# Dense-tap sampling on the Vector engine: the row-weighted columns move from the PSUM ring into an SBUF scratch before their reduction

A Trainium2 kernel in raw Bass, reviewed for correctness before it was run.

## The reference

~~~python
import numpy as np
import jax
import jax.numpy as jnp
def _softmax(x, axis=-1):
    return jax.nn.softmax(x, axis=axis)
def _gelu(x):
    return jax.nn.gelu(x, approximate=True)
def _silu(x):
    return jax.nn.silu(x)
def _sigmoid(x):
    return jax.nn.sigmoid(x)
def _layernorm(x, axis=-1, eps=1e-5):
    m = jnp.mean(x, axis=axis, keepdims=True)
    v = jnp.var(x, axis=axis, keepdims=True)
    return (x - m) / jnp.sqrt(v + eps)
def _scatter_add(tgt, idx, src, axis=0):
    return tgt.at[idx].add(src)
def _segment_sum(src, seg, n):
    return jax.ops.segment_sum(src, seg, n)
kernel_name = 'mk_conv_seq_d2_conv_nchw128_c274ec'
def setup_inputs(seed: int = 0):
    np.random.seed(seed)
    _w = jnp.asarray
    def _rec_inputs():
        import jax
        import jax.numpy as jnp
        _gk = jax.random.key(seed)
        x = -0.0005207 + 1.001 * jax.random.normal(jax.random.fold_in(_gk, 1), (4, 128, 64, 64), jnp.float32)
        return x
    x = _rec_inputs()
    def _L0_conv_setup():
        import jax, jax.numpy as jnp
        import numpy as np
        GROUPS = 32
        HEADS = 4
        EPS = 1e-05
        def group_norm(x, w, b):
            B, C, H, W = x.shape
            xg = x.reshape(B, GROUPS, C // GROUPS, H, W)
            mean = xg.mean(axis=(2, 3, 4), keepdims=True)
            var = xg.var(axis=(2, 3, 4), keepdims=True)
            xg = (xg - mean) * jax.lax.rsqrt(var + EPS)
            x = xg.reshape(B, C, H, W)
            return x * w[None, :, None, None] + b[None, :, None, None]
        key = jax.random.key(seed)
        ks = jax.random.split(key, 3)
        B, C, H, W = (4, 128, 64, 64)
        x = jax.random.normal(ks[0], (B, C, H, W), dtype=jnp.float32)
        norm_w = jnp.ones((C,), dtype=jnp.float32)
        norm_b = jnp.zeros((C,), dtype=jnp.float32)
        qkv_w = jax.random.normal(ks[1], (3 * C, C), dtype=jnp.float32) * (1.0 / np.sqrt(C))
        qkv_b = jnp.zeros((3 * C,), dtype=jnp.float32)
        proj_w = jax.random.normal(ks[2], (C, C), dtype=jnp.float32) * (1.0 / np.sqrt(C))
        proj_b = jnp.zeros((C,), dtype=jnp.float32)
        return {'x': x, 'norm_w': norm_w, 'norm_b': norm_b, 'qkv_w': qkv_w, 'qkv_b': qkv_b, 'proj_w': proj_w, 'proj_b': proj_b}
    _L0_conv_all = _L0_conv_setup()
    _L0_conv_in = {k: v for k, v in _L0_conv_all.items() if k in ('norm_w', 'norm_b', 'qkv_w', 'qkv_b', 'proj_w', 'proj_b', )}
    del _L0_conv_all
    def _L1_conv_setup():
        import jax, jax.numpy as jnp
        import numpy as np
        from jax import lax
        C = 128
        G = 8
        K = 3
        KK = K * K
        PAD = 1
        def conv2d(x, w, pad):
            return lax.conv_general_dilated(x, w, window_strides=(1, 1), padding=((pad, pad), (pad, pad)), dimension_numbers=('NCHW', 'OIHW', 'NCHW'))
        def deform_conv_v2(x, offset, mask, weight, bias):
            B, Cin, H, W = x.shape
            Cg = Cin // G
            off = offset.reshape(B, G, KK, 2, H, W)
            off_y, off_x = (off[:, :, :, 0], off[:, :, :, 1])
            m = mask.reshape(B, G, KK, H, W)
            kyy, kxx = jnp.meshgrid(jnp.arange(K), jnp.arange(K), indexing='ij')
            kyy = kyy.reshape(KK).astype(x.dtype)
            kxx = kxx.reshape(KK).astype(x.dtype)
            yy = jnp.arange(H, dtype=x.dtype)
            xx = jnp.arange(W, dtype=x.dtype)
            py = yy[None, None, None, :, None] - PAD + kyy[None, None, :, None, None] + off_y
            px = xx[None, None, None, None, :] - PAD + kxx[None, None, :, None, None] + off_x
            y0 = jnp.floor(py)
            x0 = jnp.floor(px)
            ly = py - y0
            lx = px - x0
            xg = x.reshape(B, G, Cg, H * W)
            def gather(yi, xi):
                valid = ((yi >= 0) & (yi <= H - 1) & (xi >= 0) & (xi <= W - 1)).astype(x.dtype)
                yc = jnp.clip(yi, 0, H - 1).astype(jnp.int32)
                xc = jnp.clip(xi, 0, W - 1).astype(jnp.int32)
                idx = (yc * W + xc).reshape(B, G, 1, KK * H * W)
                v = jnp.take_along_axis(xg, idx, axis=3).reshape(B, G, Cg, KK, H, W)
                return v * valid[:, :, None]
            val = gather(y0, x0) * ((1 - ly) * (1 - lx))[:, :, None] + gather(y0, x0 + 1) * ((1 - ly) * lx)[:, :, None] + gather(y0 + 1, x0) * (ly * (1 - lx))[:, :, None] + gather(y0 + 1, x0 + 1) * (ly * lx)[:, :, None]
            val = val * m[:, :, None]
            w = weight.reshape(-1, G, Cg, KK)
            out = jnp.einsum('bgckhw,ogck->bohw', val, w)
            return out + bias[None, :, None, None]
        key = jax.random.key(seed)
        ks = jax.random.split(key, 7)
        B, H, W = (4, 128, 128)
        feat_l = jax.random.normal(ks[0], (B, C, H, W), jnp.float32)
        feat_s = jax.random.normal(ks[1], (B, C, H // 2, W // 2), jnp.float32)
        W_off = jax.random.normal(ks[2], (C, 2 * C, 1, 1), jnp.float32) * (1.0 / np.sqrt(2 * C))
        W_om = jax.random.normal(ks[3], (G * 3 * KK, C, K, K), jnp.float32) * 0.01
        b_om = jax.random.normal(ks[4], (G * 3 * KK,), jnp.float32) * 0.01
        W_dcn = jax.random.normal(ks[5], (C, C, K, K), jnp.float32) * (1.0 / np.sqrt(C * KK))
        b_dcn = jax.random.normal(ks[6], (C,), jnp.float32) * 0.01
        return {'feat_l': feat_l, 'feat_s': feat_s, 'W_off': W_off, 'W_om': W_om, 'b_om': b_om, 'W_dcn': W_dcn, 'b_dcn': b_dcn}
    _L1_conv_all = _L1_conv_setup()
    _L1_conv_in = {k: v for k, v in _L1_conv_all.items() if k in ('feat_s', 'W_off', 'W_om', 'b_om', 'W_dcn', 'b_dcn', )}
    del _L1_conv_all
    return {
        "x": x,
        "L0_conv_norm_w": _L0_conv_in["norm_w"],
        "L0_conv_norm_b": _L0_conv_in["norm_b"],
        "L0_conv_qkv_w": _L0_conv_in["qkv_w"],
        "L0_conv_qkv_b": _L0_conv_in["qkv_b"],
        "L0_conv_proj_w": _L0_conv_in["proj_w"],
        "L0_conv_proj_b": _L0_conv_in["proj_b"],
        "L1_conv_feat_s": _L1_conv_in["feat_s"],
        "L1_conv_W_off": _L1_conv_in["W_off"],
        "L1_conv_W_om": _L1_conv_in["W_om"],
        "L1_conv_b_om": _L1_conv_in["b_om"],
        "L1_conv_W_dcn": _L1_conv_in["W_dcn"],
        "L1_conv_b_dcn": _L1_conv_in["b_dcn"],
    }
def reference(x, L0_conv_norm_w, L0_conv_norm_b, L0_conv_qkv_w, L0_conv_qkv_b, L0_conv_proj_w, L0_conv_proj_b, L1_conv_feat_s, L1_conv_W_off, L1_conv_W_om, L1_conv_b_om, L1_conv_W_dcn, L1_conv_b_dcn):
    import jax
    import jax.numpy as jnp
    def _L0_conv_ref(x, norm_w, norm_b, qkv_w, qkv_b, proj_w, proj_b):
        import jax, jax.numpy as jnp
        import numpy as np
        GROUPS = 32
        HEADS = 4
        EPS = 1e-05
        def group_norm(x, w, b):
            B, C, H, W = x.shape
            xg = x.reshape(B, GROUPS, C // GROUPS, H, W)
            mean = xg.mean(axis=(2, 3, 4), keepdims=True)
            var = xg.var(axis=(2, 3, 4), keepdims=True)
            xg = (xg - mean) * jax.lax.rsqrt(var + EPS)
            x = xg.reshape(B, C, H, W)
            return x * w[None, :, None, None] + b[None, :, None, None]
        B, C, H, W = x.shape
        hd = C // HEADS
        skip = x
        xn = group_norm(x, norm_w, norm_b)
        qkv = jnp.einsum('bchw,oc->bohw', xn, qkv_w) + qkv_b[None, :, None, None]
        q, k, v = jnp.split(qkv, 3, axis=1)
        q = q.reshape(B, HEADS, hd, H * W).transpose(0, 1, 3, 2)
        k = k.reshape(B, HEADS, hd, H * W).transpose(0, 1, 3, 2)
        v = v.reshape(B, HEADS, hd, H * W).transpose(0, 1, 3, 2)
        scale = hd ** (-0.5)
        attn = jnp.einsum('bhqd,bhkd->bhqk', q, k) * scale
        attn = jax.nn.softmax(attn, axis=-1)
        o = jnp.einsum('bhqk,bhkd->bhqd', attn, v)
        o = o.transpose(0, 1, 3, 2).reshape(B, C, H, W)
        o = jnp.einsum('bchw,oc->bohw', o, proj_w) + proj_b[None, :, None, None]
        return o + skip
    def _L1_conv_ref(feat_l, feat_s, W_off, W_om, b_om, W_dcn, b_dcn):
        import jax, jax.numpy as jnp
        import numpy as np
        from jax import lax
        C = 128
        G = 8
        K = 3
        KK = K * K
        PAD = 1
        def conv2d(x, w, pad):
            return lax.conv_general_dilated(x, w, window_strides=(1, 1), padding=((pad, pad), (pad, pad)), dimension_numbers=('NCHW', 'OIHW', 'NCHW'))
        def deform_conv_v2(x, offset, mask, weight, bias):
            B, Cin, H, W = x.shape
            Cg = Cin // G
            off = offset.reshape(B, G, KK, 2, H, W)
            off_y, off_x = (off[:, :, :, 0], off[:, :, :, 1])
            m = mask.reshape(B, G, KK, H, W)
            kyy, kxx = jnp.meshgrid(jnp.arange(K), jnp.arange(K), indexing='ij')
            kyy = kyy.reshape(KK).astype(x.dtype)
            kxx = kxx.reshape(KK).astype(x.dtype)
            yy = jnp.arange(H, dtype=x.dtype)
            xx = jnp.arange(W, dtype=x.dtype)
            py = yy[None, None, None, :, None] - PAD + kyy[None, None, :, None, None] + off_y
            px = xx[None, None, None, None, :] - PAD + kxx[None, None, :, None, None] + off_x
            y0 = jnp.floor(py)
            x0 = jnp.floor(px)
            ly = py - y0
            lx = px - x0
            xg = x.reshape(B, G, Cg, H * W)
            def gather(yi, xi):
                valid = ((yi >= 0) & (yi <= H - 1) & (xi >= 0) & (xi <= W - 1)).astype(x.dtype)
                yc = jnp.clip(yi, 0, H - 1).astype(jnp.int32)
                xc = jnp.clip(xi, 0, W - 1).astype(jnp.int32)
                idx = (yc * W + xc).reshape(B, G, 1, KK * H * W)
                v = jnp.take_along_axis(xg, idx, axis=3).reshape(B, G, Cg, KK, H, W)
                return v * valid[:, :, None]
            val = gather(y0, x0) * ((1 - ly) * (1 - lx))[:, :, None] + gather(y0, x0 + 1) * ((1 - ly) * lx)[:, :, None] + gather(y0 + 1, x0) * (ly * (1 - lx))[:, :, None] + gather(y0 + 1, x0 + 1) * (ly * lx)[:, :, None]
            val = val * m[:, :, None]
            w = weight.reshape(-1, G, Cg, KK)
            out = jnp.einsum('bgckhw,ogck->bohw', val, w)
            return out + bias[None, :, None, None]
        B, Cc, H, W = feat_l.shape
        feat_up = jax.image.resize(feat_s, (B, Cc, H, W), method='bilinear')
        offset_feat = conv2d(jnp.concatenate([feat_l, feat_up * 2], axis=1), W_off, pad=0)
        om = conv2d(offset_feat, W_om, pad=1) + b_om[None, :, None, None]
        o1, o2, mask = jnp.split(om, 3, axis=1)
        offset = jnp.concatenate([o1, o2], axis=1)
        mask = jax.nn.sigmoid(mask)
        feat_align = jax.nn.relu(deform_conv_v2(feat_up, offset, mask, W_dcn, b_dcn))
        return feat_align + feat_l
    def _gn(v, G=32, eps=1e-5):
        B_, C_, H_, W_ = v.shape
        g = v.reshape(B_, G, C_ // G, H_, W_)
        m = jnp.mean(g, axis=(2, 3, 4), keepdims=True)
        s = jnp.var(g, axis=(2, 3, 4), keepdims=True)
        return ((g - m) / jnp.sqrt(s + eps)).reshape(v.shape)
    def _ln_c(v, eps=1e-6):
        m = jnp.mean(v, axis=1, keepdims=True)
        s = jnp.var(v, axis=1, keepdims=True)
        return (v - m) / jnp.sqrt(s + eps)
    def _ln_t(v, eps=1e-5):
        m = jnp.mean(v, axis=-1, keepdims=True)
        s = jnp.var(v, axis=-1, keepdims=True)
        return (v - m) / jnp.sqrt(s + eps)
    def _to_tokens(v):
        B_, C_, H_, W_ = v.shape
        return v.reshape(B_, C_, H_ * W_).transpose(0, 2, 1)
    def _from_tokens(t, like):
        B_, C_, H_, W_ = like.shape
        return t.transpose(0, 2, 1).reshape(B_, C_, H_, W_)
    x = _L0_conv_ref(x, L0_conv_norm_w, L0_conv_norm_b, L0_conv_qkv_w, L0_conv_qkv_b, L0_conv_proj_w, L0_conv_proj_b)
    x = _L1_conv_ref(x, L1_conv_feat_s, L1_conv_W_off, L1_conv_W_om, L1_conv_b_om, L1_conv_W_dcn, L1_conv_b_dcn)
    return x
_drawn_inputs = setup_inputs
def setup_inputs(seed=0):
    import zlib
    import numpy as np
    out = dict(_drawn_inputs(seed))
    spreads = {'L0_conv_norm_w': (1.0, 0.2),
     'L0_conv_norm_b': (0.0, 0.1),
     'L0_conv_qkv_b': (0.0, 0.1),
     'L0_conv_proj_b': (0.0, 0.1)}
    factors = {'L1_conv_b_om': 8.0, 'L1_conv_b_dcn': 7.987}
    for name, (base, spread) in spreads.items():
        noise = np.random.default_rng([zlib.crc32(name.encode()), seed]).standard_normal(out[name].shape)
        drawn = base * np.exp(spread * noise) if base else spread * noise
        out[name] = jnp.asarray(drawn.astype(out[name].dtype))
    for name, factor in factors.items():
        out[name] = (out[name] * factor).astype(out[name].dtype)
    return out
~~~

## The kernel before

This version passed the check below.

Parts that the change does not touch are left out, as marked.

~~~python
import numpy as np
import concourse.bass as bass
from concourse import mybir
from contextlib import ExitStack
B, C, HEIGHT, WIDTH = 4, 128, 64, 64
N = HEIGHT * WIDTH
HEADS = 4
HD = C // HEADS
GN_GROUP = 4
GROUPS, TAPS = 8, 9
GC = C // GROUPS
SAMPLES = GROUPS * TAPS
QB = 512
SUB = QB // 128
STEPS_B = N // QB
STEPS = B * STEPS_B
KT = N // 128
PADW = WIDTH + 2
TABLE_TILES = -(-((HEIGHT + 1) * PADW) // 128)
TABLE_ROWS = TABLE_TILES * 128
FEAT_ROWS = TABLE_ROWS + PADW + 2
CORNERS = (0, 1, PADW, PADW + 1)
PATCH = len(CORNERS) * GC
OMC = 3 * SAMPLES
EPS = 1e-5
SCALE = float(HD) ** -0.5
ROUND = 12582912.0
USE_GN = 2
USE_K = N // 1024
USE_V = KT // 8
USES_KV = USE_GN + USE_K + USE_V
USE_Q = 1
USE_MAX = SUB * HEADS * (N // 1024)
USE_M = 2
USE_S = KT * 2
DENSE = 1
PICKED = TAPS - DENSE
PARTS = 4
CUTS = tuple(min(2 * part, PICKED) for part in range(PARTS + 1))
LAST_TAPS = CUTS[PARTS] - CUTS[PARTS - 1] + DENSE
USE_D = DENSE * (2 + GROUPS)
KT_TILE = KT // SUB
USES_PLAIN = USE_Q + USE_MAX + USE_M + USE_S + 1
USES_ATT = USES_PLAIN + SUB * USE_D
HALF = HEIGHT // 2
PART_ROWS = ((0, 1, 0, 1), (2, 0))
QPART_ROWS = ((0, 0, 1, 1), (0, 2))
USES_OM = SUB // 2
RUN, RESTS = 2, 3
STEP_COLS = SUB + 1
assert USES_KV % 2 == 0 and USES_PLAIN % 2 == 0 and USE_D % 2 == 0 and USES_OM % 2 == 0
assert KT_TILE == GROUPS and DENSE <= 2
DVE_KV, DVE_ATT, DVE_OM, DVE_POINTS, DVE_SAMPLE = 14, 9, 2, 11, 2
EXP_PARTS = (1, 4, 7, 10, 13, 16, 19, 22, 25, 28, 31)
def build(nc, x, fs, fpad, wq, wk, wv, wproj, woff, wom, wdcn, cols, bv, bom, ident, grp,
          base, steps, g8, out):
    f32, bf16, i32 = mybir.dt.float32, mybir.dt.bfloat16, mybir.dt.int32
    ACT, ALU, AX = mybir.ActivationFunctionType, mybir.AluOpType, mybir.AxisListType
    patches = [nc.dram_tensor(f"patches{b}", (TABLE_ROWS * GROUPS, PATCH), f32, kind="Internal").ap() for b in range(B)]
    k_parts = nc.dram_tensor("k_parts", (3, C, N), bf16, kind="Internal").ap()
    q_parts = nc.dram_tensor("q_parts", (3, C, QB), bf16, kind="Internal").ap()
    with ExitStack() as ctx:
        def sb(name, shape, dt=f32):
            return ctx.enter_context(nc.sbuf_tensor(name, shape, dt))
        def ps(name, shape):
            return ctx.enter_context(nc.psum_tensor(name, shape, f32))
        def sem(name):
            return ctx.enter_context(nc.semaphore(name))
# ... lines 69 to 74 left out
        bv_s, bom_s = sb("bv_s", [128, C]), sb("bom_s", [128, OMC])
        ident_s, ident_b, grp_s = sb("ident_s", [128, 128]), sb("ident_b", [128, 128], bf16), sb("grp_s", [128, 128])
        base_s, g8_s = sb("base_s", [128, 2 * SAMPLES]), sb("g8_s", [128, SAMPLES])
        steps_s = sb("steps_s", [128, STEPS + 1, STEP_COLS])
        ones_s = sb("ones_s", [128, HD])
        k1 = sb("k1", [128, HEADS, N], bf16)
        k2 = sb("k2", [67, HEADS, N], bf16)
        v = sb("v", [128, KT, C])
        v_bytes = v[:, :, :].rearrange("p k c -> p (k c)")
        k_made = v_bytes[:, 0:1536].bitcast(bf16).rearrange("p (a n) -> p a n", a=3)
        k_rest = v_bytes[:, 1536:2560]
        p = sb("p", [128, 4, 2, QB])
        xb = p[:, :, :, :].rearrange("p a b n -> p (a b n)")
        q_made = xb[:, 0:768].bitcast(bf16).rearrange("p (a n) -> p a n", a=3)
        q_rest = xb[:, 1024:1536]
        q1 = sb("q1", [128, HEADS, QB], bf16)
        q2 = sb("q2", [67, HEADS, QB], bf16)
        xs, fs_s, shared = sb("xs", [128, QB]), sb("fs_s", [128, QB]), sb("shared", [128, QB])
        xn = on = ofs = shared
        mx = sb("mx", [128, SUB * HEADS, 4])
        nm = sb("nm", [128, SUB * HEADS])
        m3 = sb("m3", [128, SUB * HEADS, 3], bf16)
        feat_new, feat_old = sb("feat_new", [128, QB]), sb("feat_old", [128, QB])
        gn = sb("gn", [128, 16])
        mean_c, stat2, mean_g, var_g = gn[:, 0:2], gn[:, 2:3], gn[:, 3:4], gn[:, 4:5]
        std_g, dif, gain, shift = gn[:, 5:6], gn[:, 6:7], gn[:, 7:8], gn[:, 8:9]
        bns = sb("bns", [128, STEPS_B, 6])
        patch_in, patch_out = sb("patch_in", [128, 2, 4, C]), sb("patch_out", [128, GROUPS, 4, GC])
        win = sb("win", [128, 3, 13, WIDTH])
        ROW_A, ROW_B = 0, 4
        om = sb("om", [128, SUB, OMC])
        pos, flo = sb("pos", [128, 2 * SAMPLES]), sb("flo", [128, 2 * SAMPLES])
        tmp = sb("tmp", [128, 2 * SAMPLES])
        lu = sb("lu", [128, SUB, 2, SAMPLES, 2])
        idx = sb("idx", [128, SUB, SAMPLES], i32)
        g = sb("g", [128, PARTS, 2 * GROUPS, PATCH])
        val = sb("val", [128, 2 * C])
        vt = sb("vt", [128, LAST_TAPS, 128])
        rl = sb("rl", [128, 128])
        carrier = sb("carrier", [128, 2 + PICKED * GROUPS // RUN * RESTS])
        fx = sb("fx", [128, HALF, C])
        dpos = sb("dpos", [128, SUB, 2, DENSE * GROUPS])
        hats = sb("hats", [128, DENSE * GROUPS * (128 + HEIGHT)])
        hx = hats[:, 0:DENSE * GROUPS * 128]
        hy = hats[:, DENSE * GROUPS * 128:]
        dval = sb("dval", [128, 2, DENSE * C])
        minus_x = sb("minus_x", [128, 1])
        plus_x = base_s[:, SAMPLES + 4 * GROUPS:SAMPLES + 4 * GROUPS + 1]
        ring = [ps(f"ring{i}", [128, 2, 512]) for i in range(2)]
        ps_o, ps_l = ps("ps_o", [128, 512]), ps("ps_l", [128, 512])
        ps_x = [ps(f"ps_x{i}", [128, 512]) for i in range(2)]
        turned, aligned = ps_x[0], ps_x[1][:, 0:128]
        consts_loaded, act_setup, dve_setup = sem("consts_loaded"), sem("act_setup"), sem("dve_setup")
        x_loaded, patch_copied, patch_stored = sem("x_loaded"), sem("patch_copied"), sem("patch_stored")
        patch_loaded = [sem("patch_loaded0"), sem("patch_loaded1")]
        gn_stats, std_ready, xn_ready = sem("gn_stats"), sem("std_ready"), sem("xn_ready")
        k_high, k_spilled, k_loaded = sem("k_high"), sem("k_spilled"), sem("k_loaded")
        q_spilled, q_loaded, projected, feat_ready = sem("q_spilled"), sem("q_loaded"), sem("projected"), sem("feat_ready")
        ring_full, ring_free = sem("ring_full"), [sem("ring_free0"), sem("ring_free1")]
        tile_loaded, xn_tile, q_high = sem("tile_loaded"), sem("xn_tile"), sem("q_high")
        max_ready = sem("max_ready")
        p_full, p_used, o_ready = sem("p_full"), sem("p_used"), sem("o_ready")
        win_ready, exp_ready = sem("win_ready"), sem("exp_ready")
        idx_ready = [sem(f"idx_ready{t}") for t in range(SUB)]
        gathered = [sem(f"gathered{part}") for part in range(PARTS)]
        val_ready, val_turned, vt_ready, vt_used = sem("val_ready"), sem("val_turned"), sem("vt_ready"), sem("vt_used")
        fx_loaded, hats_ready = sem("fx_loaded"), sem("hats_ready")
        relu_done, relu_used, out_stored = sem("relu_done"), sem("relu_used"), sem("out_stored")
        dve_kv, dve_att, dve_om, dve_points = sem("dve_kv"), sem("dve_att"), sem("dve_om"), sem("dve_points")
        dve_sample, dve_feats, dve_dense = sem("dve_sample"), sem("dve_feats"), sem("dve_dense")
        carrier_set, carried, rested = sem("carrier_set"), sem("carried"), sem("rested")
        block = ctx.enter_context(nc.Block())
        const_loads = [(wq_s, wq), (wk_s, wk), (wv_s, wv), (wproj_s, wproj),
                       (woff_s, woff), (wom_s, wom), (wdcn_s, wdcn), (cols_s, cols), (bv_s, bv), (bom_s, bom),
                       (ident_s, ident), (grp_s, grp), (base_s, base), (steps_s, steps), (g8_s, g8)]
        Q_LOADS = len(QPART_ROWS[0]) + len(QPART_ROWS[1])
        K_LOADS = USE_K * (len(PART_ROWS[0]) + len(PART_ROWS[1]))
        CONSTS = 16 * len(const_loads)
        def positive(value):
            return not isinstance(value, int) or value > 0
        def before_kv(b, k):
            return b * (USES_KV // 2 + STEPS_B * (USES_OM // 2)) + halves_before(b * STEPS_B) + k // 2
        def dense_tiles(s):
            if not isinstance(s, int):
                return (0, 1, 2, 3)
            return tuple(t for t in range(SUB) if s > 0 and 0 <= tile_number(s - 1, t) < STEPS * SUB)
        def halves_before(s):
            if not isinstance(s, int) or 2 <= s <= STEPS:
                return s * (USES_ATT // 2) - 5 * USE_D // 2
            if s > STEPS:
                return halves_before(STEPS) + len(dense_tiles(STEPS)) * USE_D // 2
            return s * (USES_PLAIN // 2)
        def uses_in(s):
            plain = 0 if isinstance(s, int) and s >= STEPS else USES_PLAIN
            return plain + len(dense_tiles(s)) * USE_D
        def before_att(s, b, k):
            oms = STEPS if isinstance(s, int) and s > STEPS else s
            return halves_before(s) + oms * (USES_OM // 2) + b * (USES_KV // 2) + USES_KV // 2 + k // 2
        def before_om(s, b, k):
            return halves_before(s) + uses_in(s) // 2 + b * (USES_KV // 2) + USES_KV // 2 + s * (USES_OM // 2) + k // 2
        def first_use(s, kt):
            dense, (t, j) = dense_tiles(s), divmod(kt, KT_TILE)
            behind = USE_D * sum(d < t for d in dense) + (t in dense) * (2 * DENSE * (j > 0) + DENSE * j)
            if isinstance(s, int) and s >= STEPS:
                return (s - STEPS) + behind
# ... lines 180 to 182 left out
        def score_use(s, kt, pair):
            t, j = divmod(kt, KT_TILE)
            dense = t in dense_tiles(s)
            return first_use(s, kt) + (2 * DENSE if dense and j == 0 else 0) + (2 * pair if dense else pair)
        def dense_use(s, t, j, d):
            spread = (0, 1) if isinstance(s, int) and s >= STEPS else (1, 2)
            return first_use(s, t * KT_TILE + j) + (2 * DENSE if j == 0 else 0) + spread[0] + spread[1] * d
        def part_number(s, t, part):
            return tile_number(s, t) * PARTS + part
# ... lines 192 to 194 left out
        def parts_at(s, kt):
            k = EXP_PARTS.index(kt) if kt in EXP_PARTS else len(EXP_PARTS)
            return ((k // PARTS, k % PARTS),) if k < len(EXP_PARTS) and exists(s - 1, k // PARTS) else ()
        def tile_number(s, t):
            return s * SUB + (t - 1)
        def uses_of(s, t):
            return s if t == 0 else s + 1
        def wait_slot_free(eng, before, k):
            if positive(before):
                eng.wait_ge(ring_free[k % 2], before)
        def wait_slot_read(eng, before, k):
            eng.wait_ge(ring_free[k % 2], before + 1)
        def wait_slot_full(eng, before, k):
            eng.wait_ge(ring_full, before * 2 + (k % 2 + 1))
        class InOrder:
            def __init__(self, eng, semaphore, first):
                self.eng, self.sem, self.first, self.n = eng, semaphore, first, 0
# ... lines 212 to 237 left out
        def _(sp):
# ... lines 239 to 254 left out
            def step(s, b, fresh):
                attend, _, _, late, _ = does(s)
                if attend:
# ... lines 258 to 260 left out
                    sp.dma_start(fs_s[:, :], fs[bass.ds(s, 1), :, :].rearrange("s c n -> c (s n)")).then_inc(tile_loaded, 16)
                    wait_slot_read(sp, before_att(s, b, 0), 0)
                    sp.dma_start(q_parts.rearrange("a c n -> c a n"), q_made).then_inc(q_spilled, 16)
                    sp.wait_ge(q_spilled, s * 16 + 16)
# ... lines 265 to 268 left out
                if fresh:
                    if positive(b):
                        k = dense_use(s, 0, GROUPS - 1, DENSE - 1)
                        wait_slot_full(sp, before_att(s, b, k), k)
                    for i in range(2):
                        rows = slice((i * HALF + 1) * PADW, ((i + 1) * HALF + 1) * PADW)
# ... lines 275 to 328 left out
        def _(act):
# ... lines 330 to 358 left out
            def head(s, b):
                if isinstance(s, int) and s < B:
                    for j in range(2):
                        load_patches(s, j)
                wait_slot_full(act, before_att(s, b, 0), 0)
                nc.scalar.activation(q_made[:, 0, :], ring[0][:, 0, :], ACT.Identity, bias=q_bias).then_inc(q_high, 1)
            def make_hats(s, b, t):
                for d in range(DENSE):
                    wide = hx[:, d * GROUPS * 128:(d + 1) * GROUPS * 128]
                    high = hy[:, d * GROUPS * HEIGHT:(d + 1) * GROUPS * HEIGHT]
                    k = hat_use(s, t, d, 0)
                    wait_slot_full(act, before_att(s, b, k), k)
                    nc.scalar.activation(wide, ring[k % 2][:, :, :].rearrange("p i n -> p (i n)"), ACT.Abs,
                                         bias=plus_x, scale=-1.0).then_inc(ring_free[k % 2], 1)
                    k = hat_use(s, t, d, 1)
                    wait_slot_full(act, before_att(s, b, k), k)
                    nc.scalar.activation(high, ring[k % 2][:, 0, :], ACT.Abs).then_inc(ring_free[k % 2], 1)
                for axis in range(2):
                    k = hat_use(s, t, DENSE - 1, axis)
                    wait_slot_read(act, before_att(s, b, k), k)
                nc.scalar.activation(hats[:, :], hats[:, :], ACT.Relu, bias=ones_s[:, 0:1], scale=-1.0).then_inc(hats_ready, 1)
            def exps(s, b, kt):
                if kt % KT_TILE == 0 and kt // KT_TILE in dense_tiles(s):
                    make_hats(s, b, kt // KT_TILE)
                for pair in range(2):
                    u = score_use(s, kt, pair)
                    n = 2 * kt + pair
                    wait_slot_full(act, before_att(s, b, u), u)
                    used = s * KT + (kt - 1)
                    if positive(used):
                        act.wait_ge(p_used, used)
                    nc.scalar.activation(p[:, n % 4, :, :], ring[u % 2][:, :, :], ACT.Exp, scale=SCALE)\
                        .then_inc(ring_free[u % 2], 1)
                if isinstance(s, int) and s < B:
                    for j in range(kt * TABLE_TILES // KT, (kt + 1) * TABLE_TILES // KT):
# ... lines 394 to 408 left out
            def step(s, b, fresh):
# ... lines 410 to 415 left out
                if attend:
# ... lines 417 to 423 left out
                    for t, part in parts_at(s, KT - 1):
                        sample_part(s - 1, t, part)
                    wait_slot_full(act, before_att(s, b, u), u)
                    nc.scalar.copy(ofs[:, :], ring[u % 2][:, 1, :]).then_inc(ring_free[u % 2], 1)
                else:
                    for t in dense_tiles(s):
# ... lines 430 to 443 left out
        def _(pe):
# ... lines 445 to 470 left out
            def queries(s, b):
                pe.wait_ge(xn_tile, s + 1)
                wait_slot_free(pe, before_att(s, b, 0), 0)
                mm(ring[0][:, 0, :], wq_s[:, :], xn[:, :], start=True, stop=True).then_inc(ring_full, 1)
            def scores_for_max(s, b, sub0, sub1):
                for sub in range(sub0, sub1):
                    for h in range(HEADS):
                        for c in range(4):
                            u = USE_Q + (sub * HEADS + h) * 4 + c
                            wait_slot_free(pe, before_att(s, b, u), u)
                            for i in range(2):
                                lo = (2 * c + i) * 512
# ... lines 483 to 485 left out
            def max_to_rows(s, b):
                pe.wait_ge(max_ready, s + 1)
                for k in range(USE_M):
                    u = USE_Q + USE_MAX + k
                    wait_slot_free(pe, before_att(s, b, u), u)
                    for i in range(2):
                        for h in range(HEADS):
# ... lines 493 to 495 left out
                for k in range(USE_M):
                    u = USE_Q + USE_MAX + k
                    wait_slot_read(pe, before_att(s, b, u), u)
            def scores_of_pair(s, b, kt, pair):
                u = score_use(s, kt, pair)
                wait_slot_free(pe, before_att(s, b, u), u)
                n = slice(kt * 128, (kt + 1) * 128)
                for i in range(2):
# ... lines 504 to 507 left out
            def distances(s, b, t):
                pe.wait_ge(idx_ready[t], uses_of(s - 1, t))
                for d in range(DENSE):
                    k = hat_use(s, t, d, 0)
                    wait_slot_free(pe, before_att(s, b, k), k)
                    for j in range(GROUPS):
                        at = d * GROUPS + j
# ... lines 515 to 517 left out
                    k = hat_use(s, t, d, 1)
                    wait_slot_free(pe, before_att(s, b, k), k)
                    high = ring[k % 2][:, 0, :].rearrange("p (j y) -> p j y", y=HEIGHT)
                    mm(high, ident_s[:, :], dpos[:, t, 0, d * GROUPS:(d + 1) * GROUPS].unsqueeze(2).to_broadcast([128, GROUPS, HEIGHT]),
# ... lines 522 to 524 left out
            def columns_of_group(s, b, t, j, d, fresh):
                k = dense_use(s, t, j, d)
                wait_slot_free(pe, before_att(s, b, k), k)
                if j == 0 and d == 0:
                    pe.wait_ge(hats_ready, tile_number(s - 1, t) + 1)
# ... lines 530 to 546 left out
            def weigh(s, b, kt):
                for pair in range(2):
                    u = score_use(s, kt, pair)
                    wait_slot_read(pe, before_att(s, b, u), u)
                if kt == 0 and positive(s):
                    pe.wait_ge(o_ready, s)
# ... lines 553 to 559 left out
            def project(s, b):
                u = uses_in(s) - 1
                pe.wait_ge(o_ready, s + 1)
                wait_slot_free(pe, before_att(s, b, u), u)
                mm(ring[u % 2][:, 0, :], wproj_s[:, :], on[:, :], start=True, stop=True).then_inc(projected, 1)
                pe.wait_ge(feat_ready, s + 1)
# ... lines 566 to 642 left out
        def _(dve):
            V = nc.vector
# ... lines 645 to 650 left out
            dve.wait_ge(consts_loaded, CONSTS)
            V.tensor_scalar(minus_x[:, :], plus_x, -1.0, None, ALU.mult).then_inc(dve_setup, 1)
            def split(then, src, bias, made, rest):
                then(V.scalar_tensor_tensor(rest, src, bias, made[:, 0, :], ALU.add, ALU.subtract))
                then(V.tensor_copy(made[:, 1, :], rest))
                return V.tensor_sub(made[:, 2, :], rest, made[:, 1, :])
            def prepare(b):
# ... lines 658 to 664 left out
                wait_slot_full(dve, before_kv(b, 0), 0)
                V.tensor_copy(mean_g, ring[0][:, 0, 0:1]).then_inc(ring_free[0], 1)
                wait_slot_read(dve, before_kv(b, 0), 0)
                then(V.tensor_sub(dif, mean_c[:, 0:1], mean_g))
                V.scalar_tensor_tensor(stat2, dif, dif, mean_c[:, 1:2], ALU.mult, ALU.add).then_inc(gn_stats, 1)
                wait_slot_full(dve, before_kv(b, 1), 1)
                V.tensor_copy(var_g, ring[1][:, 0, 0:1]).then_inc(ring_free[1], 1)
                wait_slot_read(dve, before_kv(b, 1), 1)
                V.tensor_scalar(var_g, var_g, EPS, None, ALU.add).then_inc(gn_stats, 1)
                dve.wait_ge(std_ready, b + 1)
                then(V.reciprocal(gain, std_g))
                then(V.tensor_mul(gain, gain, norm_w))
                then(V.tensor_mul(dif, mean_g, gain))
                then(V.tensor_sub(shift, norm_b, dif))
                V.tensor_scalar(xb, xb, gain, shift, ALU.mult, ALU.add).then_inc(xn_ready, 1)
                for c in range(USE_K):
                    u = USE_GN + c
                    dve.wait_ge(k_high, b * USE_K + c + 1)
                    split(then, ring[u % 2][:, :, :].rearrange("p i n -> p (i n)"), k_bias, k_made, k_rest)\
                        .then_inc(ring_free[u % 2], 1)
                    wait_slot_read(dve, before_kv(b, u), u)
                dve.wait_ge(k_spilled, b * (16 * USE_K) + 16 * USE_K)
                for c in range(USE_V):
                    u = USE_GN + USE_K + c
                    wait_slot_full(dve, before_kv(b, u), u)
                    V.tensor_tensor(v[:, 8 * c:8 * c + 8, :], ring[u % 2][:, :, :].rearrange("p i (k n) -> p (i k) n", n=128),
                                    bv_s[:, :].unsqueeze(1).to_broadcast([128, 8, 128]), ALU.add).then_inc(ring_free[u % 2], 1)
                assert then.n == DVE_KV, then.n
            def queries(s, b, then):
                dve.wait_ge(tile_loaded, s * 32 + 32)
                V.tensor_scalar(xn[:, :], xs[:, :], gain, shift, ALU.mult, ALU.add).then_inc(xn_tile, 1)
                dve.wait_ge(q_high, s + 1)
                split(then, ring[0][:, 0, :], q_bias, q_made, q_rest).then_inc(ring_free[0], 1)
            def maxima(s, b, sub0, sub1):
                for n in range(sub0 * HEADS, sub1 * HEADS):
                    for c in range(4):
                        u = USE_Q + n * 4 + c
                        wait_slot_full(dve, before_att(s, b, u), u)
                        V.tensor_reduce(mx[:, n, c:c + 1], ring[u % 2][:, :, :], AX.XY, ALU.max).then_inc(ring_free[u % 2], 1)
            def split_max(s, b, then):
                for u in (USE_Q + USE_MAX - 2, USE_Q + USE_MAX - 1):
                    wait_slot_read(dve, before_att(s, b, u), u)
                then(V.tensor_reduce(nm[:, :], mx[:, :, :], AX.X, ALU.max, negate=True))
                for part in range(2):
# ... lines 709 to 711 left out
                for k in range(USE_M):
                    u = USE_Q + USE_MAX + k
                    wait_slot_full(dve, before_att(s, b, u), u)
                    for i in range(2):
                        sub = 2 * k + i
                        last = V.tensor_copy(q2[64:67, :, sub * 128:(sub + 1) * 128],
                                             ring[u % 2][64:67, i, :].rearrange("p (h n) -> p h n", h=HEADS))
                    last.then_inc(ring_free[u % 2], 1)
            def project(s, b, then):
                dve.wait_ge(p_used, s * KT + KT)
                then(V.reciprocal(on[:, :], ps_l[:, :]))
                V.tensor_mul(on[:, :], ps_o[:, :], on[:, :]).then_inc(o_ready, 1)
            def new_features(s, b):
                u = uses_in(s) - 1
                dve.wait_ge(projected, s + 1)
                V.scalar_tensor_tensor(feat_new[:, :], ring[u % 2][:, 0, :], proj_b, xs[:, :], ALU.add, ALU.add)\
                    .then_inc(feat_ready, 1)
                wait_slot_read(dve, before_att(s, b, u), u)
            columns = ((slice(1, WIDTH), slice(0, WIDTH - 1)), (slice(0, WIDTH), slice(0, WIDTH)),
                       (slice(0, WIDTH - 1), slice(1, WIDTH)))
            def shift_window(s, then):
                last_row = win[:, :, ROW_B + 8, :]
                V.tensor_copy(win[:, :, ROW_A:ROW_A + 3, :], win[:, :, ROW_B + 6:ROW_B + 9, :])
                then(V.tensor_scalar(win[:, :, ROW_B, :], last_row, edge(s), None, ALU.mult))
            def edge(s):
                return steps_s[:, bass.ds(s, 1), SUB:SUB + 1].rearrange("p s c -> p (s c)")
            def fill_window(s):
                rows = ofs[:, :].rearrange("p (r w) -> p r w", w=WIDTH)
                for d, (to, of) in enumerate(columns):
                    if not isinstance(s, int) or s < STEPS:
                        V.tensor_copy(win[:, d, ROW_B + 1:ROW_B + 9, to], rows[:, :, of])
                    last = V.tensor_scalar(win[:, d, ROW_A + 3, to], ofs[:, of], edge(s), None, ALU.mult)
                last.then_inc(win_ready, 1)
            def offsets_out(s, b, then):
                fill_window(s)
                for k in range(om_uses(s)):
                    wait_slot_full(dve, before_om(s, b, k), k)
                    V.tensor_tensor(om[:, 2 * k:2 * k + 2, :], ring[k % 2][:, :, 0:OMC],
                                    bom_s[:, :].unsqueeze(1).to_broadcast([128, 2, OMC]), ALU.add).then_inc(ring_free[k % 2], 1)
                dve.wait_ge(exp_ready, s + 1)
                m = om[:, :, 2 * SAMPLES:]
                then(V.tensor_scalar(m, m, 1.0, None, ALU.add))
                then(V.reciprocal(m, m))
            def points(s, t):
                then = InOrder(dve, dve_points, tile_number(s, t) * DVE_POINTS)
                def first_row():
                    step, col = (s - 1, SUB - 1) if t == 0 else (s, t - 1)
                    return steps_s[:, bass.ds(step, 1), col:col + 1].rearrange("p s c -> p (s c)")
                y, xx = slice(0, SAMPLES), slice(SAMPLES, 2 * SAMPLES)
                then(V.tensor_scalar(tmp[:, y], base_s[:, y], first_row(), None, ALU.add))
                V.tensor_add(pos[:, xx], base_s[:, xx], om[:, t, xx])
                then(V.tensor_add(pos[:, y], tmp[:, y], om[:, t, y]))
                then(V.tensor_scalar(pos[:, :], pos[:, :], -1.0, float(HEIGHT), ALU.max, ALU.min))
                V.tensor_copy(dpos[:, t, :, :], pos[:, :].rearrange("p (a j) -> p a j", a=2)[:, :, PICKED * GROUPS:])
                then(V.tensor_scalar(flo[:, :], pos[:, :], ROUND, None, ALU.add))
                then(V.tensor_scalar(flo[:, :], flo[:, :], ROUND, None, ALU.subtract))
                then(V.tensor_tensor(tmp[:, :], flo[:, :], pos[:, :], ALU.is_gt))
                then(V.tensor_sub(flo[:, :], flo[:, :], tmp[:, :]))
                then(V.tensor_scalar(flo[:, :], flo[:, :], float(HEIGHT - 1), None, ALU.min))
                frac = lu[:, t, :, :, 1].rearrange("p a j -> p (a j)")
                then(V.tensor_sub(frac, pos[:, :], flo[:, :]))
                V.tensor_scalar(lu[:, t, :, :, 0].rearrange("p a j -> p (a j)"), frac, -1.0, 1.0, ALU.mult, ALU.add)
                then(V.scalar_tensor_tensor(tmp[:, y], flo[:, y], float(PADW * GROUPS), g8_s[:, :], ALU.mult, ALU.add))
                V.scalar_tensor_tensor(idx[:, t, :], flo[:, xx], float(GROUPS), tmp[:, y], ALU.mult, ALU.add)\
                    .then_inc(idx_ready[t], 1)
                then(V.tensor_tensor(lu[:, t, 0, :, :], lu[:, t, 0, :, :],
                                     om[:, t, 2 * SAMPLES:].unsqueeze(2).to_broadcast([128, SAMPLES, 2]), ALU.mult))
                assert then.n == DVE_POINTS, then.n
            def sample_part(s, t, part):
                n, m = tile_number(s, t), part_number(s, t, part)
                if part == 1 and positive(n):
                    if t == 2:
                        move_features(s + 1)
                    add_tile(n - 1, (t - 1) % SUB)
                then = InOrder(dve, dve_sample, m * DVE_SAMPLE)
                if positive(m):
                    dve.wait_ge(vt_ready, m)
                j0, j1 = CUTS[part] * GROUPS, CUTS[part + 1] * GROUPS
                w4 = turned[:, 512 - 4 * (j1 - j0):512]
                then(V.tensor_tensor(w4.rearrange("p (j a b) -> p j a b", a=2, b=2),
                                     lu[:, t, 0, j0:j1, :].unsqueeze(3).to_broadcast([128, j1 - j0, 2, 2]),
                                     lu[:, t, 1, j0:j1, :].unsqueeze(2).to_broadcast([128, j1 - j0, 2, 2]), ALU.mult))
                dve.wait_ge(gathered[part], (n + 1) * (16 * (j1 - j0)))
                picked = g[:, part, 0:j1 - j0, :]
                patch = picked.rearrange("p j (k c) -> p (j k) c", c=GC)
                then(V.tensor_tensor(patch, patch, w4.unsqueeze(2).to_broadcast([128, (j1 - j0) * 4, GC]), ALU.mult))
                V.tensor_reduce(val[:, 0:(j1 - j0) * GC].rearrange("p (j c) -> p j c", c=GC),
                                picked.rearrange("p j (k c) -> p j c k", c=GC), AX.X, ALU.add).then_inc(val_ready, 1)
            def add_tile(n, t):
                dve.wait_ge(relu_done, n + 1)
                first = (t - 1) % SUB * 128
                V.tensor_add(feat_old[:, first:first + 128], feat_old[:, first:first + 128], rl[:, :]).then_inc(relu_used, 1)
            def dense_group(s, b, t, j):
                n = tile_number(s - 1, t)
                for d in range(DENSE):
                    k = dense_use(s, t, j, d)
                    then = InOrder(dve, dve_dense, (n * GROUPS + j) * DENSE + d)
                    wait_slot_full(dve, before_att(s, b, k), k)
                    if j == 0 and d == 0 and positive(n - 1):
                        dve.wait_ge(val_turned, (n - 1) * PARTS)
                    at = d * GROUPS + j
                    cells = ring[k % 2][:, :, :].rearrange("p i (y c) -> p (i y) c", c=GC)
                    then(V.tensor_tensor(cells, cells, hy[:, at * HEIGHT:(at + 1) * HEIGHT].unsqueeze(2).to_broadcast([128, HEIGHT, GC]),
                                         ALU.mult))
                    V.tensor_reduce(dval[:, t % 2, at * GC:(at + 1) * GC], cells.rearrange("p y c -> p c y"), AX.X, ALU.add)\
                        .then_inc(ring_free[k % 2], 1)
                if j == GROUPS - 1:
                    for back in ((j, 0), (j, 1)) if DENSE == 2 else ((j - 1, 0), (j, 0)):
                        k = dense_use(s, t, *back)
                        wait_slot_read(dve, before_att(s, b, k), k)
                    masked = dval[:, t % 2, :].rearrange("p (j c) -> p j c", c=GC)
                    V.tensor_tensor(masked, masked, om[:, t, 2 * SAMPLES + PICKED * GROUPS:].unsqueeze(2)
                                    .to_broadcast([128, DENSE * GROUPS, GC]), ALU.mult)
            def move_features(s):
                then = InOrder(dve, dve_feats, s - 1)
                if not isinstance(s, int) or s > 1:
                    dve.wait_ge(out_stored, (s - 1) * 16)
                then(V.tensor_copy(feat_old[:, :], feat_new[:, :]))
            def step(s, b, fresh):
                attend, offsets, sample, late, _ = does(s)
                att = InOrder(dve, dve_att, s * DVE_ATT)
                omt = InOrder(dve, dve_om, s * DVE_OM)
                if attend:
                    queries(s, b, att)
                    for sub in range(SUB):
                        maxima(s, b, sub, sub + 1)
                        if late:
                            sample_part(s - 2, 3, sub)
                    split_max(s, b, att)
                    if (1 <= s) if isinstance(s, int) else True:
                        points(s - 1, 3)
                    for kt in range(KT):
                        if kt // KT_TILE in dense_tiles(s):
                            dense_group(s, b, kt // KT_TILE, kt % KT_TILE)
                        for t, part in parts_at(s, kt):
                            sample_part(s - 1, t, part)
                    project(s, b, att)
                    new_features(s, b)
                    shift_window(s, att)
                else:
                    for part in range(PARTS):
                        sample_part(s - 2, 3, part)
                    if s == STEPS:
                        points(s - 1, 3)
                    for t in dense_tiles(s):
                        for j in range(GROUPS):
                            dense_group(s, b, t, j)
                        for part in range(PARTS):
                            if t < 2 or t == 2 and part < PARTS - 1:
                                sample_part(s - 1, t, part)
                    if offsets:
                        V.tensor_copy(win[:, :, ROW_A:ROW_A + 3, :], win[:, :, ROW_B + 6:ROW_B + 9, :])
                if offsets:
                    offsets_out(s, b, omt)
                    for t in range(2):
                        if exists(s, t):
                            points(s, t)
                if 2 in sample:
                    sample_part(s - 1, 2, PARTS - 1)
                if (s < STEPS) if isinstance(s, int) else True:
                    points(s, 2)
                assert not attend or att.n == DVE_ATT, att.n
# ... lines 874 to 891 left out
def kernel(x, L0_conv_norm_w, L0_conv_norm_b, L0_conv_qkv_w, L0_conv_qkv_b, L0_conv_proj_w, L0_conv_proj_b,
# ... lines 893 to 905 left out
    fpad = np.zeros((B, FEAT_ROWS, C), feat.dtype)
    fpad[:, :(HEIGHT + 2) * PADW].reshape(B, HEIGHT + 2, PADW, C)[:, 1:-1, 1:-1] = feat.transpose(0, 2, 3, 1)
    taps = om_order(np.asarray(L1_conv_W_om)).reshape(OMC, C, TAPS).transpose(1, 2, 0)
    arrays = dict(
# ... lines 910 to 917 left out
    for name, a in arrays.items():
        ins[f"in_{name}"] = np.ascontiguousarray(a)
        args.append(nc.dram_tensor(f"in_{name}", a.shape, mybir.dt.from_np(a.dtype), kind="ExternalInput").ap())
    out = nc.dram_tensor("out", (STEPS, C, QB), mybir.dt.float32, kind="ExternalOutput").ap()
# ... lines 922 to 925 left out
~~~

## The change

The dense tap's column values used to be multiplied by the row hats in place in their PSUM ring slot and then reduced from that slot. The new code multiplies from the ring into an SBUF tensor `cells`, laid out with the 64 rows innermost. The ring slot is therefore released one instruction earlier, and the reduction reads contiguous SBUF. `dve_dense` now counts finished reductions, and the mask multiply at the end of a tile waits for all eight.

~~~diff
--- before.py
+++ after.py
@@ -116,8 +116,9 @@
         dpos = sb("dpos", [128, SUB, 2, DENSE * GROUPS])
         hats = sb("hats", [128, DENSE * GROUPS * (128 + HEIGHT)])
         hx = hats[:, 0:DENSE * GROUPS * 128]
         hy = hats[:, DENSE * GROUPS * 128:]
+        cells = sb("cells", [128, GC, HEIGHT])
         dval = sb("dval", [128, 2, DENSE * C])
         minus_x = sb("minus_x", [128, 1])
         plus_x = base_s[:, SAMPLES + 4 * GROUPS:SAMPLES + 4 * GROUPS + 1]
         ring = [ps(f"ring{i}", [128, 2, 512]) for i in range(2)]
@@ -804,22 +805,19 @@
             def dense_group(s, b, t, j):
                 n = tile_number(s - 1, t)
                 for d in range(DENSE):
                     k = dense_use(s, t, j, d)
-                    then = InOrder(dve, dve_dense, (n * GROUPS + j) * DENSE + d)
                     wait_slot_full(dve, before_att(s, b, k), k)
                     if j == 0 and d == 0 and positive(n - 1):
                         dve.wait_ge(val_turned, (n - 1) * PARTS)
                     at = d * GROUPS + j
-                    cells = ring[k % 2][:, :, :].rearrange("p i (y c) -> p (i y) c", c=GC)
-                    then(V.tensor_tensor(cells, cells, hy[:, at * HEIGHT:(at + 1) * HEIGHT].unsqueeze(2).to_broadcast([128, HEIGHT, GC]),
-                                         ALU.mult))
-                    V.tensor_reduce(dval[:, t % 2, at * GC:(at + 1) * GC], cells.rearrange("p y c -> p c y"), AX.X, ALU.add)\
-                        .then_inc(ring_free[k % 2], 1)
+                    columns = ring[k % 2][:, :, :].rearrange("p i (y c) -> p c (i y)", c=GC)
+                    high = hy[:, at * HEIGHT:(at + 1) * HEIGHT].unsqueeze(1).to_broadcast([128, GC, HEIGHT])
+                    V.tensor_tensor(cells[:, :, :], columns, high, ALU.mult).then_inc(ring_free[k % 2], 1)
+                    wait_slot_read(dve, before_att(s, b, k), k)
+                    V.tensor_reduce(dval[:, t % 2, at * GC:(at + 1) * GC], cells[:, :, :], AX.X, ALU.add).then_inc(dve_dense, 1)
                 if j == GROUPS - 1:
-                    for back in ((j, 0), (j, 1)) if DENSE == 2 else ((j - 1, 0), (j, 0)):
-                        k = dense_use(s, t, *back)
-                        wait_slot_read(dve, before_att(s, b, k), k)
+                    dve.wait_ge(dve_dense, (n + 1) * (DENSE * GROUPS))
                     masked = dval[:, t % 2, :].rearrange("p (j c) -> p j c", c=GC)
                     V.tensor_tensor(masked, masked, om[:, t, 2 * SAMPLES + PICKED * GROUPS:].unsqueeze(2)
                                     .to_broadcast([128, DENSE * GROUPS, GC]), ALU.mult)
             def move_features(s):
~~~

## The check

The check is the build for the chip, then a run in the instruction-level simulator with its race detector on. The run must end, and the outputs must be finite and agree with the reference within bounds. The ways it can end:

A. it passes
B. a data race: two accesses to the same memory (SBUF, PSUM or DRAM) that nothing orders, a PSUM bank conflict among them
C. a semaphore race: a wait that different increments can meet, or an increment or clear that is not ordered with a wait and can change what the wait sees
D. deadlock or hang: instructions wait on each other for ever, whether the build finds the cycle, the simulator stops, or the run times out
E. NaN or inf turns up in an output or on the way
F. wrong values: finite, but they differ from the reference by more than the check allows
G. a read of memory that was never written or still holds another tile's data, or an access out of bounds
H. the build refuses the kernel: no space, an operand or instruction that the hardware rules do not allow, or a check of the builder such as low-precision accumulation
I. the chip stops the program with an error

## The review, before the run

**Ring slot.** PE writes the slot, and DVE reads it after `wait_slot_full(dve, before_att(s, b, k), k)`. The release moves from the reduce to the multiply, which is now the only reader. `ring_free` still gets one increment per use, so `before_att` stays right.

**RAW on `cells`.** The multiply increments `ring_free[k % 2]`, and `wait_slot_read(dve, before_att(s, b, k), k)` waits for exactly that increment. Use k+2 cannot be produced before it. Safe.

**`hy` against ACT.** ACT rewrites `hy` in `make_hats` after the second hat use is full. In attended steps the order is s0, d, s1 per kt, then h0, h1. h0 takes the parity of the last dense use, so PE waits for that multiply. In the tail steps the order is d6, d7, h0, h1, and h1 waits for d7. The multiply is the reader of `hy` and carries the increment. Safe.

**`dve_dense` counts.** Each tile adds 8. n starts at 0 (s=1, t=1) and ends at 127 (s=33, t=0) without gaps. `(n + 1) * (DENSE * GROUPS)` is therefore exact, and its top value is 1024, as before. Only DVE is seen to increment it. No deadlock follows, since each new wait is on an instruction already issued.

**`dval`.** The mask now waits for all eight reductions. Reuse of the half is still held by `val_turned`. Safe.

**Shapes and values.** `"p i (y c) -> p c (i y)"` has i step 512 and y step 16 with 32 values, so (i y) merges to step 16, count 64. `high` is [128, 16, 64]. The reduce over X gives [128, 16], the width of the `dval` slice. The sum is the same as before. The local name `columns` does not disturb the outer tuple that `fill_window` uses.

**Operand rules.** The multiply has one PSUM and one SBUF input and an fp32 SBUF output. The reduce is SBUF to SBUF. Both are legal.

**SBUF space.** `cells` adds 4096 bytes per partition. The visible tensors plus plausible weight sizes come to about 207,900 bytes. That makes about 212,000 against about 208 KiB (the usable space that the Trainium skill's SBUF page gives). It is tight, and the weight declarations are not shown, but it probably fits.

**WAR on `cells`, the place that deserves the least trust.** There is one buffer for all groups. Reduce(j) reads it, and multiply(j+1) overwrites it. The only waits between them are `wait_slot_full` for the next dense use and, at some kt, waits inside `sample_part`.

At kt 0 to 1, `parts_at(s, 0)` is empty, so nothing else intervenes. The next dense use is k+3. PE may fill it once use k+1, a score slot freed by ACT's exp, is released. That chain never touches reduce(j).

`wait_slot_read` covers only the multiply. `dve_dense` is incremented by reduce(j) but waited on only under `if j == GROUPS - 1`. All that is left is DVE queue order.

The old form had no such hazard. It worked inside the ring slot, and the reduce itself freed that slot.

The surrounding code does not lean on queue order for this pattern:
- The K loop ends each trip with `wait_slot_read(dve, before_kv(b, u), u)` before `k_rest` is rewritten.
- `shift_window` waits on its second instruction although only later writes of the rows it read follow.

The Trainium skill's VectorE page says that its pipeline flush is not a data-visibility fence. Its measurement, however, is of read-after-write. A detector that grants program order for write-after-read would pass this. One that asks for a completed wait between conflicting accesses reports reduce(j) against multiply(j+1) at the first dense tile, s=1, t=1, j=0 to 1.

The missing line is a wait such as `dve.wait_ge(dve_dense, (n * GROUPS + j) * DENSE + d)` before the multiply, or a second buffer with the matching count.

Chances: A 37%, B 50%, C 1%, D 1%, E 1%, F 1%, G 1%, H 7%, I 1%.

Forecast: B

## The result

The version failed with a data race.

~~~text
RaceCondition: Single-core race (core 0)
WRITE(cells) without proper synchronization with prior op READ(cells) which is DVE instruction #260, but this WRITE is only synchronized with DVE instructions through #259.
Prior Instruction I-25488 : DVE TensorReduce wait:S[ring_free0]>=116 out=[dt.float32@dval_set+128:[[256, 128], [1, 16]]] in=[dt.float32@cells_set:[[1024, 128], [64, 16], [1, 64]]] op=AluOpType.add axis=AxisListType.X  update:S[dve_dense]++1
Current Instruction I-25490 : DVE TensorTensor wait:S[ring_full]>=234 out=[dt.float32@cells_set:[[1024, 128], [1, 1024]]] in=[dt.float32@ring1_set:[[1024, 128], [1, 16], [16, 64]], dt.float32@hats_set+1088:[[1536, 128], [0, 16], [1, 64]]] op=AluOpType.mult  update:S[ring_free1]++1
~~~

## The repair

A later version passed the same check. Against the failing version:

~~~diff
--- before.py
+++ after.py
@@ -806,18 +806,21 @@
                 n = tile_number(s - 1, t)
                 for d in range(DENSE):
                     k = dense_use(s, t, j, d)
                     wait_slot_full(dve, before_att(s, b, k), k)
                     if j == 0 and d == 0 and positive(n - 1):
                         dve.wait_ge(val_turned, (n - 1) * PARTS)
                     at = d * GROUPS + j
                     columns = ring[k % 2][:, :, :].rearrange("p i (y c) -> p c (i y)", c=GC)
                     high = hy[:, at * HEIGHT:(at + 1) * HEIGHT].unsqueeze(1).to_broadcast([128, GC, HEIGHT])
+                    summed = (n * GROUPS + j) * DENSE + d
+                    if positive(summed):
+                        dve.wait_ge(dve_dense, summed)
                     V.tensor_tensor(cells[:, :, :], columns, high, ALU.mult).then_inc(ring_free[k % 2], 1)
                     wait_slot_read(dve, before_att(s, b, k), k)
                     V.tensor_reduce(dval[:, t % 2, at * GC:(at + 1) * GC], cells[:, :, :], AX.X, ALU.add).then_inc(dve_dense, 1)
                 if j == GROUPS - 1:
                     dve.wait_ge(dve_dense, (n + 1) * (DENSE * GROUPS))
                     masked = dval[:, t % 2, :].rearrange("p (j c) -> p j c", c=GC)
                     V.tensor_tensor(masked, masked, om[:, t, 2 * SAMPLES + PICKED * GROUPS:].unsqueeze(2)
                                     .to_broadcast([128, DENSE * GROUPS, GC]), ALU.mult)
             def move_features(s):
~~~

## Why

**The fault.** `cells` is one buffer shared by all groups. In `dense_group`, the multiply `V.tensor_tensor(cells[:, :, :], columns, high, ALU.mult)` writes it. `V.tensor_reduce(dval[:, t % 2, at * GC:(at + 1) * GC], cells[:, :, :], AX.X, ALU.add)` reads it. Within a tile, no wait on that reduce's increment comes before the next group's multiply overwrites the buffer.

**Which trip the tool names.** The reduce's output offset, `dval_set+128`, is the odd half of `dval` with `at` = 0. The multiply's input `hats_set+1088` is 1024 + 64, the row hats for `at` = 1. So the pair is the reduce of j = 0 and the multiply of j = 1.

The semaphore values fix the rest. For s = 1 and b = 0, `before_att` gives 66 + 1 + 5 + k // 2 = 72 + k // 2. Part of `first_use` is left out above. Reading it as 67 + 2 * kt + `behind` gives these values:

- At t = 1, j = 0 (kt = 8), `first_use` is 83 and `dense_use` is 86. That is `ring0`, and `wait_slot_read` waits for 72 + 43 + 1 = 116.
- At j = 1 (kt = 9), `first_use` is 88 and `dense_use` is 89. That is `ring1`, and `wait_slot_full` waits for (72 + 44) * 2 + 2 = 234.

Both values equal those in the message, so this is the first dense tile of the run and its first pair of groups.

**Order of events in DVE's stream.**

1. Multiply j = 0 writes `cells` and increments `ring_free[0]`.
2. DVE waits for `ring_free0` >= 116, which proves that multiply complete.
3. Reduce j = 0 reads `cells` and increments `dve_dense`.
4. `parts_at` adds nothing here, since 8 is not in `EXP_PARTS`. DVE's next wait is `ring_full` >= 234.
5. Multiply j = 1 writes `cells`.

The wait in step 4 is met by PE. PE could fill use 89 once use 87, a score slot freed by ACT's exp, was free. That chain does not pass through the reduce. Among DVE's own instructions, the check therefore counts the multiply as ordered only behind those whose completion DVE had waited for. This fits "only synchronized with DVE instructions through #259", with the reduce as #260.

The reduce does increment `dve_dense`, but the changed code waited on it only under `if j == GROUPS - 1`. The version before had no shared scratch. It multiplied in place in the ring slot, and the reduce itself freed that slot.

**The repair.** `summed = (n * GROUPS + j) * DENSE + d` counts the reductions issued before this multiply. `dve.wait_ge(dve_dense, summed)` makes the multiply wait for all of them. At the reported pair n = 0 and j = 1, so the wait is for 1, which is the increment of reduce j = 0.

The wait is on an instruction earlier in the same queue, so it cannot deadlock. This orders the two accesses, so it cures the race and does not merely silence the check. `if positive(summed)` only skips the wait for zero at the first group. At j = 0 of a later tile the wait repeats what the wait before the mask already established. No line of the repair is unrelated to the fault.

**Not settled.** The run stops at the first race, so it does not show whether the values of the failing version were right. The later version's pass shows that the rest of the rewrite holds under this check.

## On a chip

Not settled by anything shown. The Trainium skill's VectorE page says the pipeline flush between Vector instructions is not a data-visibility fence, but the case it measured is a read after a write, not a write after a read. By the code, the reduce reads `cells` and the next multiply writes it in the same element order from one in-order queue, so an overtaking write looks unlikely, yet no line or page guarantees it.

## The review in hindsight

The forecast was B, and the named pair, s=1, t=1, j=0 to 1, is the one in the message. The deciding step was to ask which wait covers the reduce rather than the multiply: "`wait_slot_read` covers only the multiply." The second was to follow the ring wait back through PE to ACT's exp and find that the chain "never touches reduce(j)". The wait it proposed is the one the repair adds.

Two flaws are real. The review showed that nothing intervenes "At kt 0 to 1", but the first dense tile is t = 1, so its pair is kt 8 to 9. The conclusion survives because 8 is not in `EXP_PARTS` either.

It also left B at only 50% against 37% for a pass, unsure whether the detector grants program order on one engine. The kernel's own practice, which the review quoted from the K loop and `shift_window`, already pointed to a detector that does not.

## What to carry to other kernels

When an intermediate moves out of a ring slot into one scratch buffer, and the slot is released before the scratch's last reader, the ring's handshake no longer protects it. Find the scratch's last reader and look for a wait or an explicit drain that covers that reader before the next write, even when both run on one engine. In this check, queue order on the Vector engine did not count as ordering for a write after a read. An increment that is waited on only at the end of a group of trips does not protect a buffer that is rewritten on every trip.
